# A change to a kernel

A Trainium2 kernel in raw Bass. Each change is traced through the code before it is run; then its result is given, and at the end why.

## The inputs

The reference program's inputs, by name, type and shape:

~~~text
L0_attn_x: float32 [2, 512, 256]
L0_attn_ln_gamma: float32 [256]
L0_attn_ln_beta: float32 [256]
L0_attn_expand: float32 [1088, 256]
L0_attn_project: float32 [256, 512]
L0_attn_pos_mult: float32 []
L0_ffn_router_w: float32 [32, 256]
L0_ffn_expert_bias: float32 [32]
L0_ffn_gate_w: float32 [32, 128, 256]
L0_ffn_up_w: float32 [32, 128, 256]
L0_ffn_down_w: float32 [32, 256, 128]
L0_ffn_shared_gate_w: float32 [128, 256]
L0_ffn_shared_up_w: float32 [128, 256]
L0_ffn_shared_down_w: float32 [256, 128]
~~~

## The kernel

This version passes the check below. Parts that the changes do not touch are left out, as marked.

~~~python
from contextlib import ExitStack
from itertools import islice
import concourse.bass as bass
from concourse import mybir
F32 = mybir.dt.float32
F16 = mybir.dt.float16
I32 = mybir.dt.int32
U32 = mybir.dt.uint32
ALU = mybir.AluOpType
ACT = mybir.ActivationFunctionType
AX = mybir.AxisListType.X
P = 128
B, S, D = 2, 512, 256
T = B * S // P
TB = S // P
DC = D // P
QK = D // 8
LOC = D
E, I, K = 32, 128, 4
EW = E + 1
SLOTS = 64
NEG = -1.0e30
EPS = 1e-5
ALPHA = 7.0
LN2 = 0.6931471805599453
AHEAD = 8
RING = 3
SQ_UP = 50
LN_EXP_SET = 6
UP = 64.0
WE = 2 * 2 * I + D
C_ID, C_LT, C_ONE, C_IOTA = 0, P, 2 * P, 3 * P
C_REL, C_MASK = 4 * P, 4 * P + S
C_TOK = C_MASK + S
C_PID = C_TOK + T
C_TRI = C_PID + 1
NCONST = C_TRI + 2 * E
X_Q, X_K = 0, QK
X_LIN, X_PRE, X_VAL = 2 * QK, 2 * QK + LOC, 2 * QK + 2 * LOC
NEXP = 2 * QK + 4 * D
def attn_moe_program(nc, x, consts, small, rbias, expand, project, router, experts, out):
    x1_dram = nc.dram_tensor("x1_rows", [B * S, D], F32)
    y_dram = nc.dram_tensor("slot_rows", [SLOTS * P, D], F32)
    with ExitStack() as ctx:
        def sb(name, shape, dt=F32):
            return ctx.enter_context(nc.sbuf_tensor(name, shape, dt))
        def sem(name):
            return ctx.enter_context(nc.semaphore(name))
        bank = [ctx.enter_context(nc.psum_tensor(f"bank{n}", [P, 512], F32)) for n in range(8)]
        w_hi = sb("w_hi", [P, EW * WE], F16)
        w_lo = sb("w_lo", [P, EW * WE], F16)
        w_in = sb("w_in", [P, RING, WE])
        cst = sb("cst", [P, NCONST])
# ... lines 54 to 60 left out
        x1 = z_sb
        hT = sb("hT", [P, DC, B * S])
        x1T = hT
        qT = sb("qT", [QK, B * S])
        kT = sb("kT", [QK, B * S])
# ... lines 66 to 80 left out
        pb = sb("pb", [P, 8])
        sc16 = sb("sc16", [P, 4 * P], F16)
        lg = sb("lg", [P, T, E])
        ra = sb("ra", [P, T, E])
        re_ = sb("re_", [P, T, E])
        rb = sb("rb", [P, T, E])
        rc = sb("rc", [P, T, E])
        score = sb("score", [P, T, E])
        sel = sb("sel", [P, T, E])
        top = sb("top", [P, T, 8])
        topi = sb("topi", [P, T, 8], U32)
        topf = sb("topf", [P, T, K], F16)
        oh = sb("oh", [P, T, K, E], F16)
        prod = cst[:, C_REL:C_REL + T * K * E].rearrange("p (t k e) -> p t k e", t=T, k=K)
        pk = sb("pk", [P, T, K])
        psum_k = sb("psum_k", [P, T, 2])
        ntile_i = sb("ntile_i", [P, E], I32)
        ntile_j = sb("ntile_j", [P, E], I32)
        ntile = sb("ntile", [P, E])
        ntd = sb("ntd", [E, E])
        ntcol = sb("ntcol", [E, 1])
        base = sb("base", [P, E])
        ends = sb("ends", [P, E])
        posb = sb("posb", [P, T, E])
        slot_f = sb("slot_f", [P, T * K])
        slot_i = sb("slot_i", [P, T * K], I32)
        slot_t = sb("slot_t", [P, 2, T * K], I32)
        slot_r = sb("slot_r", [P, 2, T * K], F16)
        te_col = sb("te_col", [P, 1])
        te_row = sb("te_row", [1, SLOTS], I32)
        token = sb("token", [P, SLOTS], I32)
        ohr = ex_w[:, :, :].rearrange("p c n -> p (c n)")[:, 0:T * K * P // 2].bitcast(F16).rearrange("p (r n) -> p r n", n=T * K)
        idt = gl[:, :, :].rearrange("p a n -> p (a n)").bitcast(F16).rearrange("p (s n) -> p s n", n=T * K)
        xg = val
        y_sb = hT[:, 0, :].rearrange("p (a n) -> p a n", a=4)
        work = x_sb[:, :, :].rearrange("p t d -> p (t d)")
        def pair(at, width, dt=F32):
            both = work[:, at:at + 2 * width]
            return (both if dt == F32 else both.bitcast(dt)).rearrange("p (a n) -> p a n", a=2)
        xT, gu = pair(0, D, F16), pair(2 * D, 2 * I)
        sg, hh, hTs = pair(4 * D, I), pair(4 * D + 2 * I, I), pair(4 * D + 4 * I, P, F16)
        shared = locT[:, :, :].rearrange("p c (t d) -> p (c t) d", d=D)
        yg = w_hi[:, 0:2 * T * K * D].bitcast(F32).rearrange("p (j d) -> p j d", d=D)
        acc = s_sb[:, :, 0:D]
        fin = p_sb[:, :, 0:D]
        ident = cst[:, C_ID:C_ID + P]
        before16 = sc16[:, P:2 * P]
        ones16 = sc16[:, 2 * P:3 * P]
        iota16 = sc16[:, 3 * P:4 * P]
        ld_x = [sem(f"ld_x{b}") for b in range(B)]
        ld_c = sem("ld_c")
        ld_s = sem("ld_s")
        ld_id = sem("ld_id")
        ld_b = sem("ld_b")
        ld_ex = sem("ld_ex")
        ld_val = sem("ld_val")
        ld_pj = sem("ld_pj")
        ld_w = [sem(f"ld_w{n}") for n in range(RING)]
        whi_ready = sem("whi_ready")
        wlo_ready = sem("wlo_ready")
        vec = sem("vec")
        act_ = sem("act_")
        consts_ready = sem("consts_ready")
        var_ready = sem("var_ready")
        rstd_ready = sem("rstd_ready")
        z_ready = sem("z_ready")
        zt_done = sem("zt_done")
        h_ready = sem("h_ready")
        ex_done = sem("ex_done")
        qk_ready = sem("qk_ready")
        gelu_ready = sem("gelu_ready")
        geglu_ready = sem("geglu_ready")
        pos_ready = sem("pos_ready")
        sc_done = sem("sc_done")
# ... lines 155 to 185 left out
        slots_ready = sem("slots_ready")
        gath = [sem(f"gath{n}") for n in range(AHEAD)]
        xt_done = sem("xt_done")
        xth_ready = sem("xth_ready")
        xt_ready = sem("xt_ready")
        gu_done = sem("gu_done")
# ... lines 192 to 194 left out
        ht_done = sem("ht_done")
        hth_ready = sem("hth_ready")
        ht_ready = sem("ht_ready")
        dn_done = sem("dn_done")
        y_ready = sem("y_ready")
        y_stored = [sem(f"y_stored{n}") for n in range(4)]
        yg_in = [sem(f"yg_in{t}") for t in range(T)]
# ... lines 202 to 206 left out
        JOBS = 6 + TB
        def released(n):
            b, j = divmod(n, JOBS)
            if j < 2:
                return qk_ready, 2 * b + j + 1
            if j in (2, 4):
                return gelu_ready, 6 * b + j // 2
            return geglu_ready, 6 * b + (j // 2 if j < 6 else j - 3)
        x_rows = x.rearrange("b (t p) d -> p (b t) d", p=P)
        out_rows = out.rearrange("b (t p) d -> p (b t) d", p=P)
        x1_rows = x1_dram.ap().rearrange("(t p) d -> t p d", p=P)
        y_rows = y_dram.ap()
        ST = SLOTS + T
        LAG_PT, LAG_AV, LAG_PJ, LAG_FIN, LAG_XT, LAG_LG = 1, 2, 3, 4, 5, 6
        @block.sync
        def _(sp):
            sp.dma_start(x_sb[:, 0:TB, :], x_rows[:, 0:TB, :]).then_inc(ld_x[0], 16)
            sp.dma_start(cst[:, 0:P], consts[:, 0:P]).then_inc(ld_id, 16)
            sp.dma_start(sml[:, :], small).then_inc(ld_s, 16)
            sp.dma_start(ex_w[:, :, 0:X_VAL], expand[:, :, 0:X_VAL]).then_inc(ld_ex, 16)
            sp.dma_start(x_sb[:, TB:T, :], x_rows[:, TB:T, :]).then_inc(ld_x[1], 16)
            sp.dma_start(ex_w[:, :, X_VAL:NEXP], expand[:, :, X_VAL:NEXP]).then_inc(ld_val, 16)
            sp.dma_start(cst[:, P:NCONST], consts[:, P:NCONST]).then_inc(ld_c, 16)
            sp.dma_start(bias_e[:, :], rbias.to_broadcast([P, E])).then_inc(ld_b, 16)
            sp.dma_start(pj_w[:, :, :], project).then_inc(ld_pj, 16)
            sp.dma_start(rt_w[:, :, :], router).then_inc(ld_pj, 16)
            for e in range(RING):
                sp.dma_start(w_in[:, e, :], experts[:, e, :]).then_inc(ld_w[e], 16)
            with sp.Fori(1, EW // RING) as n:
                for j in range(RING):
                    sp.wait_ge(wlo_ready, RING * n + (j - RING + 1))
                    sp.dma_start(w_in[:, j, :], experts[:, bass.ds(RING * n + j, 1), :].rearrange("p o w -> p (o w)")).then_inc(ld_w[j], 16)
            for t in range(T):
                sp.wait_ge(x1_ready, t + 1)
                sp.dma_start(x1_rows[t], x1[:, t, :]).then_inc(x1_stored, 16)
            with sp.Fori(0, SLOTS // 4) as n:
                for j in range(4):
                    sp.wait_ge(y_ready, 4 * n + (j + 1))
                    sp.dma_start(y_rows[bass.ds(n * (4 * P) + j * P, P), :], y_sb[:, j, :]).then_inc(y_stored[j], 16)
            for t in range(T):
                sp.wait_ge(fin_ready, t + 1)
                sp.dma_start(out_rows[:, t, :], fin[:, t % 2, :]).then_inc(out_stored[t % 2], 16)
            for n in range(2):
                sp.wait_ge(out_stored[n], 16 * T // 2)
        @block.gpsimd
        def _(pool):
            pool.wait_ge(consts_ready, 1)
            pool.wait_ge(ex_done, 2 * JOBS)
            pool.tensor_copy(ohr[:, :, :], iota16.unsqueeze(2).to_broadcast([P, P, T * K])).then_inc(counted, 1)
            pool.wait_ge(exp_ready, T)
            pool.tensor_copy(idt[:, :, :], iota16[:, 0:SLOTS].unsqueeze(2).to_broadcast([P, SLOTS, T * K])).then_inc(counted, 1)
            pool.wait_ge(x1_stored, 16 * T)
            pool.wait_ge(token_ready, 1)
            for m in range(SLOTS):
                if m >= AHEAD:
                    pool.wait_ge(xt_done, m - AHEAD + 1)
                pool.indirect_dma_start(
                    xg[:, m % AHEAD, :], None, x1_dram.ap(),
                    bass.IndirectOffsetOnAxis(ap=token[:, m:m + 1], axis=0)).then_inc(gath[m % AHEAD], 16)
            pool.wait_ge(slots_ready, 1)
            for j in range(4):
                pool.wait_ge(y_stored[j], 16 * SLOTS // 4)
            for t in range(T):
                for k in range(K):
                    n = t * K + k
                    pool.indirect_dma_start(
                        yg[:, n, :], None, y_rows,
                        bass.IndirectOffsetOnAxis(ap=slot_i[:, n:n + 1], axis=0)).then_inc(yg_in[t], 16)
        @block.tensor
        def _(pe):
            def turn_z(b):
                for c in range(DC):
                    for i in range(TB):
                        t = b * TB + i
                        pe.wait_ge(z_ready, t + 1)
                        mm = pe.transpose(bank[2 * b + c][:, i * P:(i + 1) * P],
                                          z_sb[:, t, c * P:(c + 1) * P], ident)
                    mm.then_inc(zt_done, 1)
            def expand_mm(n, rows, parts, lhs, rhs):
                if n >= 4:
                    pe.wait_ge(*released(n - 4))
                for c in range(DC):
                    mm = pe.matmul(bank[4 + n % 4][0:parts, 0:rows], lhs(c), rhs(c),
                                   start=(c == 0), stop=(c == DC - 1))
                mm.then_inc(ex_done, 1)
            pe.wait_ge(ld_id, 16)
            turn_z(0)
            for b in range(B):
# ... lines 295 to 297 left out
                n = b * JOBS
                for j, (at, width) in enumerate([(X_Q, QK), (X_K, QK), (X_PRE, P), (X_LIN, P),
                                                 (X_PRE + P, P), (X_LIN + P, P)]):
                    expand_mm(n + j, S, width, lambda c: ex_w[:, c, at:at + width], lambda c: hT[:, c, toks])
                if b == 0:
                    turn_z(1)
                pe.wait_ge(ld_val, 16)
                for i in range(TB):
                    t = b * TB + i
                    expand_mm(n + 6 + i, 2 * D, P, lambda c: hT[:, c, t * P:(t + 1) * P],
                              lambda c: ex_w[:, c, X_VAL:X_VAL + 2 * D])
            def scores(t):
                b, i = divmod(t, TB)
                pe.wait_ge(qk_ready, 2 * (b + 1))
                if t >= 2:
                    pe.wait_ge(smax_ready, t - 1)
                pe.matmul(bank[t % 2][:, 0:(i + 1) * P], qT[:, t * P:(t + 1) * P],
                          kT[:, b * S:b * S + (i + 1) * P], start=True, stop=True).then_inc(sc_done, 1)
            def turn_probs(t):
                pe.wait_ge(p_ready, t + 1)
                if t >= 1:
                    pe.wait_ge(pt_ready, t)
                for j in range(t % TB + 1):
                    mm = pe.transpose(bank[2][:, j * P:(j + 1) * P], p_sb[:, t % 2, j * P:(j + 1) * P], ident)
                mm.then_inc(pt_done, 1)
            def attend(t):
# ... lines 324 to 326 left out
                if t == 0:
                    pe.wait_ge(*released(2 * JOBS - 4))
                else:
                    pe.wait_ge(at_ready, t)
                for v in range(2):
# ... lines 332 to 335 left out
            def project_mm(t):
                pe.wait_ge(at_ready, t + 1)
                pe.wait_ge(ld_pj, 32)
                if t == 0:
                    pe.wait_ge(*released(2 * JOBS - 3))
                else:
                    pe.wait_ge(y1_ready, t)
                for c in range(2 * DC):
                    lhs = locT[:, c, t * P:(t + 1) * P] if c < DC else aT[:, t % 2, (c - DC) * P:(c - DC + 1) * P]
                    mm = pe.matmul(bank[5][:, 0:D], lhs, pj_w[:, c, :], start=(c == 0), stop=(c == 2 * DC - 1))
                mm.then_inc(pj_done, 1)
            def turn_x1(t):
                pe.wait_ge(x1_ready, t + 1)
                if t == 0:
                    pe.wait_ge(*released(2 * JOBS - 2))
                else:
                    pe.wait_ge(x1t_ready, t)
                for c in range(DC):
                    mm = pe.transpose(bank[6][:, c * P:(c + 1) * P], x1[:, t, c * P:(c + 1) * P], ident)
                mm.then_inc(x1t_done, 1)
            def logits(t):
                b, i = divmod(t, TB)
                pe.wait_ge(x1t_ready, t + 1)
                if t == 0:
                    pe.wait_ge(*released(2 * JOBS - 1))
                for c in range(DC):
                    mm = pe.matmul(bank[7 if b else 3][:, i * E:(i + 1) * E], x1T[:, c, t * P:(t + 1) * P],
                                   rt_w[:, c, :], start=(c == 0), stop=(c == DC - 1))
                mm.then_inc(lg_done, 1)
            for s in range(T + LAG_LG):
                for lag, stage in ((0, scores), (LAG_LG, logits), (LAG_XT, turn_x1), (LAG_PJ, project_mm),
                                   (LAG_AV, attend), (LAG_PT, turn_probs)):
                    if 0 <= s - lag < T:
                        stage(s - lag)
            XT, GU, HT, DN = (2, 7), (3, 4), (5, 6), (0, 1)
            def turn_rows(m, j, arrived):
                if isinstance(m, int) and m >= SLOTS:
                    rows = x1[:, m - SLOTS, :]
                else:
                    pe.wait_ge(gath[j % AHEAD], arrived)
                    rows = xg[:, j % AHEAD, :]
                for c in range(DC):
                    mm = pe.transpose(bank[XT[j % 2]][:, c * P:(c + 1) * P], rows[:, c * P:(c + 1) * P], ident)
                mm.then_inc(xt_done, 1)
            def three(dst, xs, ws):
                n = len(xs)
                for c in range(n):
                    for a_, b_ in ((0, 0), (0, 1), (1, 0)):
                        mm = pe.matmul(dst, xs[c][a_], ws[c][b_], start=(c == 0 and a_ + b_ == 0),
                                       stop=(c == n - 1 and a_ == 1))
                return mm
            def gate_up_mm(m, j, w):
                pe.wait_ge(xt_ready, m + 1)
                xs = [[xT[:, j % 2, (part * DC + c) * P:(part * DC + c + 1) * P] for part in range(2)] for c in range(DC)]
                three(bank[GU[j % 2]][:, 0:2 * I], xs, w[0:DC]).then_inc(gu_done, 1)
            def turn_h(m, j):
                pe.wait_ge(hh_ready, m + 1)
                pe.transpose(bank[HT[j % 2]][:, 0:P], hh[:, j % 2, :], ident).then_inc(ht_done, 1)
            def down_mm(m, j, w):
                pe.wait_ge(ht_ready, m + 1)
                three(bank[DN[j % 2]][:, 0:D], [[hTs[:, j % 2, part * P:(part + 1) * P] for part in range(2)]],
                      w[DC:DC + 1]).then_inc(dn_done, 1)
            def rank_mm(half):
                pe.wait_ge(oh_ready, half + 1)
                if half == 0:
                    pe.wait_ge(smax_ready, T - 1)
                for t in range(half * TB, (half + 1) * TB):
                    for k in range(K):
                        first = t == 0 and k == 0
                        n = T - t
                        rhs = oh[:, t, k, :].unsqueeze(1).to_broadcast([P, n, E])
                        pe.matmul(bank[0][:, (t + 1) * E:(T + 1) * E], ones16, rhs,
                                  start=first, stop=False, skip_group_check=True)
                        mm = pe.matmul(bank[0][:, t * E:(t + 1) * E], before16, oh[:, t, k, :],
                                       start=False, stop=(t == T - 1 and k == K - 1), skip_group_check=True)
                if half == 1:
                    mm.then_inc(pos_done, 1)
            def starts_mm():
                pe.wait_ge(ntcol_ready, 1)
                pe.wait_ge(smax_ready, T)
                pe.matmul(bank[1][:, 0:2 * E], ntcol[:, :].to_broadcast([E, P]), cst[0:E, C_TRI:C_TRI + 2 * E],
                          start=True, stop=True).then_inc(start_done, 1)
            def tile_experts_mm():
                pe.wait_ge(te_ready, 1)
                pe.matmul(bank[1][0:1, 0:P], te_col[:, :], ident, start=True, stop=True).then_inc(ter_done, 1)
            def token_list_mm():
                pe.wait_ge(ohr_ready, 1)
                for n in range(T * K):
                    if n % K == 0:
                        pe.wait_ge(idt_ready, n // K + 1)
                    mm = pe.matmul(bank[0][:, 0:SLOTS], ohr[:, :, n], idt[:, :, n],
                                   start=(n == 0), stop=(n == T * K - 1))
                mm.then_inc(list_done, 1)
            rank_mm(0)
            rank_mm(1)
            starts_mm()
            tile_experts_mm()
            token_list_mm()
            pe.wait_ge(te_loaded, 1)
            pe.wait_ge(wlo_ready, EW)
            pe.wait_ge(at_ready, T)
            pe.wait_ge(r_dve, 6)
            pe.wait_ge(token_ready, 1)
            def parts_at(e):
                return [[w[:, bass.ds(e + c * 2 * I, D)] for w in (w_hi, w_lo)] for c in range(DC + 1)]
            def weights_of(first, m, back, count):
                _, es = nc.values_load_multi_w_load_instructions(
                    te_row[0:1, bass.ds(m - back, back + count)], engines=[mybir.EngineType.PE],
                    min_val=0, max_val=(E - 1) * WE,
                    skip_runtime_bounds_check_because="the experts' numbers were bounded where they were counted")
                return {first - back + i: parts_at(e) for i, e in enumerate(es)}
            def step(m, j, weights, arrived):
                whole = not isinstance(m, int)
                if whole or m + 1 < ST:
                    turn_rows(m + 1, j + 1, arrived[(j + 1) // AHEAD])
                if whole or 2 <= m < ST + 2:
                    turn_h(m - 2, j + 2)
                if whole or m < ST:
                    gate_up_mm(m, j, weights[j])
                if whole or m >= 3:
                    down_mm(m - 3, j + 1, weights[j - 3])
            turn_rows(0, 0, 16)
            ws = weights_of(0, 0, 0, AHEAD)
            for m in range(AHEAD):
                step(m, m, ws, [16, 32])
            with pe.Fori(1, SLOTS // AHEAD - 1) as n:
                ws = weights_of(0, AHEAD * n, 4, AHEAD)
                arrived = [pe.snap(16 * n + 16), pe.snap(16 * n + 32)]
                for j in range(AHEAD):
                    step(AHEAD * n + j, j, ws, arrived)
            ws = weights_of(SLOTS - AHEAD, SLOTS - AHEAD, 4, AHEAD)
            for m in range(SLOTS, ST):
                ws[m] = parts_at(E * WE)
            for m in range(SLOTS - AHEAD, ST + 3):
                step(m, m, ws, {(m + 1) // AHEAD: 16 * SLOTS // AHEAD})
        @block.vector
        def _(dve):
            steps = [0]
            def link(ins):
                steps[0] += 1
                ins.then_inc(vec, 1)
                dve.wait_ge(vec, steps[0])
            def polish(cols):
                v, r, a, c = mv[:, cols, 1:2], rs[:, cols].unsqueeze(2), nt[:, cols, 0:1], nt[:, cols, 1:2]
                link(dve.scalar_tensor_tensor(out=a, in0=v, scalar=EPS, in1=r, op0=ALU.add, op1=ALU.mult))
                link(dve.scalar_tensor_tensor(out=c, in0=a, scalar=-0.5, in1=r, op0=ALU.mult, op1=ALU.mult))
                link(dve.scalar_tensor_tensor(out=r, in0=c, scalar=1.5, in1=r, op0=ALU.add, op1=ALU.mult))
            def split_lo(e):
                dve.wait_ge(whi_ready, e + 1)
                cols = slice(e * WE, (e + 1) * WE)
                dve.scalar_tensor_tensor(out=w_lo[:, cols], in0=w_in[:, e % RING, :], scalar=UP, in1=w_hi[:, cols],
                                         op0=ALU.mult, op1=ALU.subtract).then_inc(wlo_ready, 1)
            for b in range(B):
                dve.wait_ge(ld_x[b], 16)
                for t in range(b * TB, (b + 1) * TB):
                    ins = dve.bn_stats(bst[:, t, :], x_sb[:, t, :])
                link(ins)
                for t in range(b * TB, (b + 1) * TB):
                    ins = dve.bn_aggr(mv[:, t, :], bst[:, t, :])
                ins.then_inc(var_ready, 1)
                dve.wait_ge(rstd_ready, b + 1)
                dve.wait_ge(var_ready, b + 1)
                polish(slice(b * TB, (b + 1) * TB))
                for t in range(b * TB, (b + 1) * TB):
                    dve.tensor_scalar(z_sb[:, t, :], x_sb[:, t, :], mv[:, t, 0:1], rs[:, t:t + 1],
                                      ALU.subtract, ALU.mult).then_inc(z_ready, 1)
            dve.wait_ge(ld_id, 16)
            dve.wait_ge(ld_c, 16)
# ... lines 504 to 524 left out
            def row_max(t):
                i = t % TB
                w = (i + 1) * P
                dve.wait_ge(sc_done, t + 1)
                if t >= 2:
                    dve.wait_ge(exp_ready, t - 1)
                link(dve.tensor_tensor_reduce(s_sb[:, t % 2, 0:w], bank[t % 2][:, 0:w], bmat[:, S - w:S], 1.0,
                                              3.0 * NEG, ALU.add, ALU.max, mxs[:, t, 0:1]))
                dve.tensor_scalar(mxs[:, t, 1:2], mxs[:, t, 0:1], -1.0, None, ALU.mult).then_inc(smax_ready, 1)
            def normalize_probs(t):
                w = (t % TB + 1) * P
                dve.wait_ge(exp_ready, t + 1)
                link(dve.reciprocal(mxs[:, t, 3:4], mxs[:, t, 2:3]))
                dve.tensor_scalar(p_sb[:, t % 2, 0:w], p_sb[:, t % 2, 0:w], mxs[:, t, 3:4], None,
                                  ALU.mult).then_inc(p_ready, 1)
            def residual(t):
                dve.wait_ge(pj_done, t + 1)
                if t >= 2:
                    dve.wait_ge(x1_ready, t - 1)
                link(dve.scalar_tensor_tensor(out=y1[:, t % 2, :], in0=x_sb[:, t, :], scalar=2.0,
                                              in1=bank[5][:, 0:D], op0=ALU.mult, op1=ALU.add))
                link(dve.bn_stats(bst[:, t, :], y1[:, t % 2, :]))
                dve.bn_aggr(mv[:, t, :], bst[:, t, :]).then_inc(y1_ready, 1)
            def finish_x1(t):
                dve.wait_ge(rstd2_ready, t + 1)
                polish(slice(t, t + 1))
                dve.wait_ge(zt_done, B * DC)
                dve.tensor_scalar(x1[:, t, :], y1[:, t % 2, :], mv[:, t, 0:1], rs[:, t:t + 1],
                                  ALU.subtract, ALU.mult).then_inc(x1_ready, 1)
            def half(h):
                ts = slice(h * TB, (h + 1) * TB)
                return [b[:, ts, :] for b in (lg, ra, re_, rb, rc, score, sel)]
            def logits_out(h):
                l = half(h)[0]
                dve.wait_ge(lg_done, (h + 1) * TB)
                dve.tensor_copy(l, bank[7 if h else 3][:, 0:TB * E].rearrange("p (t e) -> p t e", e=E)).then_inc(r_dve, 1)
            def one_plus(h):
                l, a, e, u, d, q, c = half(h)
                dve.wait_ge(r_act, 3 * h + 1)
                dve.tensor_scalar(u, e, 1.0, None, ALU.add).then_inc(r_dve, 1)
                dve.wait_ge(r_dve, 3 * h + 2)
                link(dve.scalar_tensor_tensor(out=d, in0=u, scalar=-1.0, in1=e, op0=ALU.add, op1=ALU.subtract))
            def softplus(h):
                l, a, e, u, d, q, c = half(h)
                dve.wait_ge(r_act, 3 * h + 2)
                link(dve.scalar_tensor_tensor(out=a, in0=l, scalar=0.0, in1=a, op0=ALU.max, op1=ALU.add))
                link(dve.tensor_tensor(a, a, d, ALU.subtract))
                dve.tensor_scalar(a, a, 2.0 ** -110, None, ALU.max).then_inc(r_dve, 1)
            def root(h):
                l, a, e, u, d, q, c = half(h)
                dve.wait_ge(r_dve, 3 * h + 3)
                dve.wait_ge(r_act, 3 * h + 3)
                link(dve.tensor_tensor(e, a, u, ALU.mult))
                link(dve.scalar_tensor_tensor(out=d, in0=e, scalar=-0.5, in1=u, op0=ALU.mult, op1=ALU.mult))
                link(dve.scalar_tensor_tensor(out=q, in0=d, scalar=1.5, in1=e, op0=ALU.add, op1=ALU.mult))
            def greatest(h):
                l, a, e, u, d, q, c = half(h)
                link(dve.tensor_tensor(c, q, bias_e[:, :].unsqueeze(1).to_broadcast([P, TB, E]), ALU.add))
                for t in range(h * TB, (h + 1) * TB):
                    ins = dve.max(top[:, t, :], sel[:, t, :])
                link(ins)
# ... lines 586 to 595 left out
            def chosen_scores(h):
                ts = slice(h * TB, (h + 1) * TB)
                dve.wait_ge(oh_ready, h + 1)
                link(dve.tensor_tensor(prod[:, ts, :, :], oh[:, ts, :, :],
                                       score[:, ts, :].unsqueeze(2).to_broadcast([P, TB, K, E]), ALU.mult))
                link(dve.tensor_reduce(pk[:, ts, :], prod[:, ts, :, :], AX, ALU.add))
            def shares():
                link(dve.tensor_reduce(psum_k[:, :, 0:1], pk[:, :, :], AX, ALU.add))
                link(dve.tensor_scalar(psum_k[:, :, 0:1], psum_k[:, :, 0:1], 1e-20, None, ALU.add))
                link(dve.reciprocal(psum_k[:, :, 1:2], psum_k[:, :, 0:1]))
                link(dve.tensor_tensor(pk[:, :, :], pk[:, :, :], psum_k[:, :, 1:2].to_broadcast([P, T, K]), ALU.mult))
            def count_tiles():
                dve.wait_ge(pos_done, 1)
                link(dve.tensor_scalar(ntile_i[:, :], bank[0][:, T * E:(T + 1) * E], float(P - 1), None, ALU.add))
                link(dve.tensor_scalar(ntile_j[:, :], ntile_i[:, :], 7, None, ALU.logical_shift_right))
                link(dve.tensor_copy(ntile[:, :], ntile_j[:, :]))
                dve.tensor_tensor_reduce(ntd[:, :], ntile[0:E, :], ident[0:E, 0:E], 1.0, 0.0, ALU.mult, ALU.add,
                                         ntcol[:, :]).then_inc(ntcol_ready, 1)
            def tile_experts():
                dve.wait_ge(start_done, 1)
                dve.tensor_scalar(base[:, :], bank[1][:, 0:E], float(P), None, ALU.mult)
                link(dve.tensor_copy(ends[:, :], bank[1][:, E:2 * E]))
                link(dve.tensor_scalar(ends[:, :], ends[:, :], cst[:, C_PID:C_PID + 1], None, ALU.is_le, ALU.add,
                                       accum_out=te_col[:, :]))
                dve.tensor_scalar(te_col[:, :], te_col[:, :], float(E - 1), None, ALU.min).then_inc(te_ready, 1)
            def find_slots():
                link(dve.tensor_tensor(posb[:, :, :], bank[0][:, 0:T * E].rearrange("p (t e) -> p t e", e=E),
                                       base[:, :].unsqueeze(1).to_broadcast([P, T, E]), ALU.add))
                link(dve.tensor_tensor(prod[:, :, :, :], oh[:, :, :, :],
                                       posb[:, :, :].unsqueeze(2).to_broadcast([P, T, K, E]), ALU.mult))
                link(dve.tensor_reduce(slot_f[:, :].rearrange("p (t k) -> p t k", k=K), prod[:, :, :, :], AX, ALU.add))
                link(dve.tensor_copy(slot_i[:, :], slot_f[:, :]))
                dve.tensor_scalar(slot_t[:, 0, :], slot_i[:, :], 7, None, ALU.logical_shift_right)
                link(dve.tensor_scalar(slot_t[:, 1, :], slot_i[:, :], P - 1, None, ALU.bitwise_and))
                dve.tensor_copy(slot_r[:, :, :], slot_t[:, :, :]).then_inc(slotr_ready, 1)
                dve.wait_ge(slotr_ready, 1)
            def expert_rows():
                dve.wait_ge(ter_done, 1)
                dve.tensor_scalar(te_row[:, :], bank[1][0:1, 0:SLOTS], float(WE), None, ALU.mult).then_inc(te_loaded, 1)
            def list_operands():
                dve.wait_ge(counted, 2)
                dve.tensor_tensor(idt[:, :, :], idt[:, :, :],
                                  slot_r[:, 0, :].unsqueeze(1).to_broadcast([P, SLOTS, T * K]), ALU.is_equal).then_inc(tile1h_ready, 1)
                dve.tensor_tensor(ohr[:, :, :], ohr[:, :, :],
                                  slot_r[:, 1, :].unsqueeze(1).to_broadcast([P, P, T * K]), ALU.is_equal).then_inc(ohr_ready, 1)
            def token_list():
                dve.wait_ge(list_done, 1)
                dve.tensor_copy(token[:, :], bank[0][:, 0:SLOTS]).then_inc(token_ready, 1)
            def low_xT(m, j):
                dve.wait_ge(xth_ready, m + 1)
                dve.tensor_tensor(xT[:, j % 2, D:2 * D], bank[(2, 7)[j % 2]][:, 0:D], xT[:, j % 2, 0:D],
                                  ALU.subtract).then_inc(xt_ready, 1)
            def clip(m, j):
                dve.wait_ge(gu_done, m + 1)
                dve.tensor_scalar(gu[:, j % 2, :], bank[(3, 4)[j % 2]][:, 0:2 * I], ALPHA * UP, -ALPHA * UP,
                                  ALU.min, ALU.max).then_inc(clipped, 1)
            def low_hT(m, j):
                dve.wait_ge(hth_ready, m + 1)
                dve.tensor_tensor(hTs[:, j % 2, P:2 * P], bank[(5, 6)[j % 2]][:, 0:P], hTs[:, j % 2, 0:P],
                                  ALU.subtract).then_inc(ht_ready, 1)
            def gate_times_up(m, j):
                dve.wait_ge(silu_ready, m + 1)
                dve.tensor_tensor(hh[:, j % 2, :], sg[:, j % 2, :], gu[:, j % 2, I:2 * I], ALU.mult).then_inc(hh_ready, 1)
            for s in range(T + LAG_LG):
                if 0 <= s - LAG_FIN < T:
                    finish_x1(s - LAG_FIN)
                if s == TB + LAG_LG:
                    one_plus(0)
                for e in islice(experts_left, int(s >= 2)):
                    split_lo(e)
                if 0 <= s - 1 < T:
                    normalize_probs(s - 1)
                if 0 <= s - LAG_PJ < T:
                    residual(s - LAG_PJ)
                if s < T:
                    row_max(s)
                for e in islice(experts_left, int(s >= 1)):
                    split_lo(e)
                if s == TB + LAG_LG - 1:
                    logits_out(0)
                if s == TB + LAG_LG:
                    softplus(0)
                if s == TB + LAG_LG + 1:
                    root(0)
            dve.wait_ge(consts_ready, 1)
            dve.wait_ge(ld_b, 16)
            greatest(0)
            logits_out(1)
            one_hots(0)
            one_plus(1)
            softplus(1)
            root(1)
            greatest(1)
            one_hots(1)
            chosen_scores(1)
            count_tiles()
            tile_experts()
            find_slots()
            expert_rows()
            list_operands()
            token_list()
            chosen_scores(0)
            shares()
            dve.drain().then_inc(slots_ready, 1)
            def step(m, j):
                whole = not isinstance(m, int)
                if whole or m + 1 < ST:
                    low_xT(m + 1, j + 1)
                if whole or 1 <= m < ST + 1:
                    gate_times_up(m - 1, j + 1)
                if whole or m < ST:
                    clip(m, j)
                if whole or 2 <= m:
                    low_hT(m - 2, j)
            low_xT(0, 0)
            step(0, 0)
            step(1, 1)
            with dve.Fori(1, ST // 2 - 1) as n:
                for j in range(2):
                    step(2 * n + j, j)
            for m in range(ST - 2, ST + 2):
                step(m, m)
            def combine(t):
                dve.wait_ge(yg_in[t], 16 * K)
                if t >= 2:
                    dve.wait_ge(fin_ready, t - 1)
                a = acc[:, t % 2, :]
                link(dve.scalar_tensor_tensor(out=a, in0=yg[:, t * K, :], scalar=pk[:, t, 0:1], in1=shared[:, t, :],
                                              op0=ALU.mult, op1=ALU.add))
                for k in range(1, K):
                    link(dve.scalar_tensor_tensor(out=a, in0=yg[:, t * K + k, :], scalar=pk[:, t, k:k + 1], in1=a,
                                                  op0=ALU.mult, op1=ALU.add))
                link(dve.tensor_tensor(a, a, x1[:, t, :], ALU.add))
                link(dve.bn_stats(bst[:, t, :], a))
                dve.bn_aggr(mv[:, t, :], bst[:, t, :]).then_inc(var3_ready, 1)
            def finish(t):
                dve.wait_ge(var3_ready, t + 1)
                dve.wait_ge(rstd3_ready, t + 1)
                polish(slice(t, t + 1))
                if t >= 2:
                    dve.wait_ge(out_stored[t % 2], 16 * (t // 2))
                dve.tensor_scalar(fin[:, t % 2, :], acc[:, t % 2, :], mv[:, t, 0:1], rs[:, t:t + 1],
                                  ALU.subtract, ALU.mult).then_inc(fin_ready, 1)
            for t in range(T + 1):
                if t < T:
                    combine(t)
                if t >= 1:
                    finish(t - 1)
        @block.scalar
        def _(act):
            steps = [0]
            def link(ins):
                steps[0] += 1
                ins.then_inc(act_, 1)
                act.wait_ge(act_, steps[0])
            def rstd(cols, ready):
                r = rs[:, cols].unsqueeze(2)
                act.activation(r, mv[:, cols, 1:2], ACT.Ln, bias=EPS).then_inc(act_, 1)
                steps[0] += 1
                act.wait_ge(act_, steps[0])
                act.activation(r, r, ACT.Exp, scale=-0.5).then_inc(ready, 1)
            def load_ln_exp():
                act.add_instruction(mybir.InstLoadActFuncSet(
                    act_func_set_id=LN_EXP_SET, name=nc.get_next_instruction_name(), engine=mybir.EngineType.Activation))
            def split_hi(e):
                act.wait_ge(ld_w[e % RING], 16 * (e // RING + 1))
                act.activation(w_hi[:, e * WE:(e + 1) * WE], w_in[:, e % RING, :], ACT.Copy, scale=UP).then_inc(whi_ready, 1)
            def copy_hT(b):
                for c in range(DC):
                    act.wait_ge(zt_done, b * DC + c + 1)
                    act.activation(hT[:, c, b * S:(b + 1) * S], bank[2 * b + c][:, :], ACT.Identity,
                                   bias=sml[:, DC + c:DC + c + 1], scale=sml[:, c:c + 1]).then_inc(h_ready, 1)
            load_ln_exp()
# ... lines 769 to 778 left out
            for b in range(B):
                n = b * JOBS
                cols = slice(b * S, (b + 1) * S)
                act.wait_ge(ex_done, n + 1)
                act.activation(qT[:, cols], bank[4 + n % 4][0:QK, :], ACT.Copy, scale=float(QK) ** -0.5).then_inc(qk_ready, 1)
                split_hi(next(experts_left))
                act.wait_ge(ex_done, n + 2)
                act.activation(kT[:, cols], bank[4 + (n + 1) % 4][0:QK, :], ACT.Copy).then_inc(qk_ready, 1)
                split_hi(next(experts_left))
                for c in range(2):
# ... lines 789 to 804 left out
            def exps(t):
                w = (t % TB + 1) * P
                act.wait_ge(smax_ready, t + 1)
                if t >= 2:
                    act.wait_ge(pt_done, t - 1)
                act.activation(p_sb[:, t % 2, 0:w], s_sb[:, t % 2, 0:w], ACT.Exp, bias=mxs[:, t, 1:2],
                               accum_out=mxs[:, t, 2:3]).then_inc(exp_ready, 1)
            def copy_pT(t):
                w = (t % TB + 1) * P
                act.wait_ge(pt_done, t + 1)
                if t >= 1:
                    act.wait_ge(av_done, t)
                act.activation(pT[:, 0:w], bank[2][:, 0:w], ACT.Copy).then_inc(pt_ready, 1)
            def copy_aT(t):
                act.wait_ge(av_done, t + 1)
                if t >= 2:
                    act.wait_ge(pj_done, t - 1)
                act.activation(aT[:, t % 2, :], bank[4][:, 0:D], ACT.Copy).then_inc(at_ready, 1)
            def rstd2(t):
                act.wait_ge(y1_ready, t + 1)
                rstd(slice(t, t + 1), rstd2_ready)
            def copy_x1T(t):
                act.wait_ge(x1t_done, t + 1)
                act.wait_ge(ex_done, 2 * JOBS)
                act.activation(x1T[:, :, t * P:(t + 1) * P], bank[6][:, 0:D].rearrange("p (c n) -> p c n", c=DC),
                               ACT.Copy).then_inc(x1t_ready, 1)
            def exp_of_logits(h):
                ts = slice(h * TB, (h + 1) * TB)
                act.wait_ge(r_dve, 3 * h + 1)
                link(act.activation(ra[:, ts, :], lg[:, ts, :], ACT.Abs))
                act.activation(re_[:, ts, :], ra[:, ts, :], ACT.Exp, scale=-1.0).then_inc(r_act, 1)
            def ln_of_sum(h):
                ts = slice(h * TB, (h + 1) * TB)
                act.wait_ge(r_dve, 3 * h + 2)
                act.activation(ra[:, ts, :], rb[:, ts, :], ACT.Ln).then_inc(r_act, 1)
            def inverse_root(h):
                ts = slice(h * TB, (h + 1) * TB)
                act.wait_ge(r_dve, 3 * h + 3)
                link(act.activation(rb[:, ts, :], ra[:, ts, :], ACT.Ln, scale=2.0 ** SQ_UP))
                act.activation(rb[:, ts, :], rb[:, ts, :], ACT.Exp, scale=-0.5, bias=0.5 * SQ_UP * LN2).then_inc(r_act, 1)
            for s in range(T + LAG_LG):
                for lag, stage in ((LAG_XT, copy_x1T), (None, split_hi), (LAG_PJ, rstd2), (LAG_AV, copy_aT),
                                   (LAG_PT, copy_pT), (0, exps), (None, split_hi)):
                    if lag is None:
                        for e in islice(experts_left, int(s >= 1)):
                            stage(e)
                    elif 0 <= s - lag < T:
                        stage(s - lag)
                if s == TB + LAG_LG - 1:
                    exp_of_logits(0)
                if s == TB + LAG_LG:
                    ln_of_sum(0)
                if s == TB + LAG_LG + 1:
                    inverse_root(0)
            exp_of_logits(1)
            ln_of_sum(1)
            inverse_root(1)
            act.wait_ge(tile1h_ready, 1)
            for t in range(T):
                part = idt[:, :, t * K:(t + 1) * K]
                act.activation(part, part, ACT.Copy, scale=cst[:, C_TOK + t:C_TOK + t + 1]).then_inc(idt_ready, 1)
            def high_xT(m, j):
                act.wait_ge(xt_done, m + 1)
                act.activation(xT[:, j % 2, 0:D], bank[(2, 7)[j % 2]][:, 0:D], ACT.Copy).then_inc(xth_ready, 1)
            def silu(m, j):
                act.wait_ge(clipped, m + 1)
                act.activation(sg[:, j % 2, :], gu[:, j % 2, 0:I], ACT.Silu, scale=1.0 / UP).then_inc(silu_ready, 1)
            def high_hT(m, j):
                act.wait_ge(ht_done, m + 1)
                act.activation(hTs[:, j % 2, 0:P], bank[(5, 6)[j % 2]][:, 0:P], ACT.Copy).then_inc(hth_ready, 1)
            def copy_y(m, j):
                if isinstance(m, int) and m >= SLOTS:
                    dst = shared[:, m - SLOTS, :]
                else:
                    if not (isinstance(m, int) and m < 4):
                        act.wait_ge(y_stored[j % 4], 16 * (m // 4) if isinstance(m, int) else 4 * m - 4 * (j % 4))
                    dst = y_sb[:, j % 4, :]
                act.wait_ge(dn_done, m + 1)
                act.activation(dst, bank[j % 2][:, 0:D], ACT.Copy, scale=1.0 / (UP * UP)).then_inc(y_ready, 1)
            def step(m, j):
                whole = not isinstance(m, int)
                if whole or m + 1 < ST:
                    high_xT(m + 1, j + 1)
                if whole or 1 <= m < ST + 1:
                    silu(m - 1, j + 1)
                if whole or m >= 4:
                    copy_y(m - 4, j)
                if whole or 2 <= m < ST + 2:
                    high_hT(m - 2, j + 2)
            high_xT(0, 0)
            for m in range(8):
                step(m, m)
            with act.Fori(2, SLOTS // 4) as n:
                for j in range(4):
                    step(4 * n + j, j)
            for m in range(SLOTS, ST + 4):
                step(m, m)
            load_ln_exp()
            for t in range(T):
                act.wait_ge(var3_ready, t + 1)
                rstd(slice(t, t + 1), rstd3_ready)
def _constants(np):
    c = np.zeros((P, NCONST), np.float32)
    p = np.arange(P)[:, None]
    n = np.arange(P)[None, :]
    c[:, C_ID:C_ID + P] = p == n
    c[:, C_LT:C_LT + P] = p < n
    c[:, C_ONE:C_ONE + P] = 1.0
    c[:, C_IOTA:C_IOTA + P] = n
    rel = np.arange(S)[None, :] - (S - P) - p
    c[:, C_REL:C_REL + S] = np.minimum(rel, 0)
    c[:, C_MASK:C_MASK + S] = np.where(rel > 0, NEG, 0.0)
    c[:, C_TOK:C_TOK + T] = np.arange(T)[None, :] * P + p
    c[:, C_PID:C_PID + 1] = p
    e = np.arange(E)[None, :]
    c[:, C_TRI:C_TRI + E] = p < e
    c[:, C_TRI + E:C_TRI + 2 * E] = p <= e
    return c
def kernel(**inputs):
    import numpy as np
    import concourse.bacc as bacc
    from concourse.bass_utils import run_bass_kernel_spmd as run
    a = {k: np.asarray(v) for k, v in inputs.items()}
    def chunked(w, lead):
        return w.T.reshape(lead, P, w.shape[0]).transpose(1, 0, 2)
    ex = a["L0_attn_expand"]
    loc, value = 2 * QK, 2 * QK + LOC
    pre = 2 * QK + 2 * D
    ex = np.concatenate([ex[0:2 * QK], ex[loc:loc + D], ex[pre:pre + D], ex[value:value + D], ex[pre + D:pre + 2 * D]])
    gate = np.concatenate([a["L0_ffn_gate_w"], a["L0_ffn_shared_gate_w"][None]])
    up = np.concatenate([a["L0_ffn_up_w"], a["L0_ffn_shared_up_w"][None]])
    dn = np.concatenate([a["L0_ffn_down_w"], a["L0_ffn_shared_down_w"][None]])
    gu = np.concatenate([gate, up], axis=1)
    gu = gu.transpose(2, 0, 1).reshape(DC, P, EW, 2 * I).transpose(1, 2, 0, 3).reshape(P, EW, 2 * 2 * I)
    small = np.concatenate([a["L0_attn_ln_gamma"].reshape(DC, P).T, a["L0_attn_ln_beta"].reshape(DC, P).T,
                            np.broadcast_to(a["L0_attn_pos_mult"].reshape(1, 1), (P, 1))], axis=1)
    arrays = {
# ... lines 942 to 947 left out
        "router": chunked(a["L0_ffn_router_w"], DC),
        "experts": np.concatenate([gu, dn.transpose(2, 0, 1)], axis=2),
    }
    arrays = {k: np.ascontiguousarray(v) for k, v in arrays.items()}
    nc = bacc.Bacc("TRN2", target_bir_lowering=False, num_devices=1)
    args = {k: nc.dram_tensor(f"in_{k}", v.shape, mybir.dt.from_np(v.dtype), kind="ExternalInput").ap()
            for k, v in arrays.items()}
    args["out"] = nc.dram_tensor("out_0", (B, S, D), F32, kind="ExternalOutput").ap()
    attn_moe_program(nc, **args)
    r = run(nc, [{f"in_{k}": v for k, v in arrays.items()}], core_ids=[0])
    return r.results[0]["out_0"]
~~~

## The check

Each version is built for the chip and then run in the instruction-level simulator with its race detector on. The run must end, and the outputs must be finite and agree with the reference within bounds. A version can fail by a data race, a semaphore race, a deadlock, NaN or inf, wrong values, a read of memory that it has not written, or a refusal by the build. The simulator fills memory that was never written with NaN and refuses most reads of bytes that still belong to an earlier tile.

## Change 1, to the kernel above

~~~diff
--- before.py
+++ after.py
@@ -113,12 +113,12 @@
         idt = gl[:, :, :].rearrange("p a n -> p (a n)").bitcast(F16).rearrange("p (s n) -> p s n", n=T * K)
         xg = val
         y_sb = hT[:, 0, :].rearrange("p (a n) -> p a n", a=4)
+        xT = hT[:, 1, :].bitcast(F16).rearrange("p (a n) -> p a n", a=4)
         work = x_sb[:, :, :].rearrange("p t d -> p (t d)")
-        def pair(at, width, dt=F32):
-            both = work[:, at:at + 2 * width]
-            return (both if dt == F32 else both.bitcast(dt)).rearrange("p (a n) -> p a n", a=2)
-        xT, gu = pair(0, D, F16), pair(2 * D, 2 * I)
-        sg, hh, hTs = pair(4 * D, I), pair(4 * D + 2 * I, I), pair(4 * D + 4 * I, P, F16)
+        def ring(at, count, width):
+            return work[:, at:at + count * width].rearrange("p (a n) -> p a n", a=count)
+        gu, sg, hh = ring(0, 2, 2 * I), ring(4 * I, 2, I), ring(6 * I, 2, I)
+        hTs = work[:, 8 * I:8 * I + 4 * P].bitcast(F16).rearrange("p (a n) -> p a n", a=4)
         shared = locT[:, :, :].rearrange("p c (t d) -> p (c t) d", d=D)
         yg = w_hi[:, 0:2 * T * K * D].bitcast(F32).rearrange("p (j d) -> p j d", d=D)
         acc = s_sb[:, :, 0:D]
@@ -386,14 +386,16 @@
                 return mm
             def gate_up_mm(m, j, w):
                 pe.wait_ge(xt_ready, m + 1)
-                xs = [[xT[:, j % 2, (part * DC + c) * P:(part * DC + c + 1) * P] for part in range(2)] for c in range(DC)]
+                xs = [[xT[:, j % 4, (part * DC + c) * P:(part * DC + c + 1) * P] for part in range(2)] for c in range(DC)]
                 three(bank[GU[j % 2]][:, 0:2 * I], xs, w[0:DC]).then_inc(gu_done, 1)
             def turn_h(m, j):
                 pe.wait_ge(hh_ready, m + 1)
                 pe.transpose(bank[HT[j % 2]][:, 0:P], hh[:, j % 2, :], ident).then_inc(ht_done, 1)
             def down_mm(m, j, w):
+                if isinstance(m, int) and m >= ST - 2:
+                    pe.wait_ge(y_ready, m - 1)
                 pe.wait_ge(ht_ready, m + 1)
-                three(bank[DN[j % 2]][:, 0:D], [[hTs[:, j % 2, part * P:(part + 1) * P] for part in range(2)]],
+                three(bank[DN[j % 2]][:, 0:D], [[hTs[:, j % 4, part * P:(part + 1) * P] for part in range(2)]],
                       w[DC:DC + 1]).then_inc(dn_done, 1)
             def rank_mm(half):
                 pe.wait_ge(oh_ready, half + 1)
@@ -446,15 +448,16 @@
                 return {first - back + i: parts_at(e) for i, e in enumerate(es)}
             def step(m, j, weights, arrived):
                 whole = not isinstance(m, int)
-                if whole or m + 1 < ST:
-                    turn_rows(m + 1, j + 1, arrived[(j + 1) // AHEAD])
                 if whole or 2 <= m < ST + 2:
                     turn_h(m - 2, j + 2)
                 if whole or m < ST:
                     gate_up_mm(m, j, weights[j])
-                if whole or m >= 3:
-                    down_mm(m - 3, j + 1, weights[j - 3])
+                if whole or m + 2 < ST:
+                    turn_rows(m + 2, j + 2, arrived[(j + 2) // AHEAD])
+                if whole or m >= 4:
+                    down_mm(m - 4, j, weights[j - 4])
             turn_rows(0, 0, 16)
+            turn_rows(1, 1, 16)
             ws = weights_of(0, 0, 0, AHEAD)
             for m in range(AHEAD):
                 step(m, m, ws, [16, 32])
@@ -466,8 +469,8 @@
             ws = weights_of(SLOTS - AHEAD, SLOTS - AHEAD, 4, AHEAD)
             for m in range(SLOTS, ST):
                 ws[m] = parts_at(E * WE)
-            for m in range(SLOTS - AHEAD, ST + 3):
-                step(m, m, ws, {(m + 1) // AHEAD: 16 * SLOTS // AHEAD})
+            for m in range(SLOTS - AHEAD, ST + 4):
+                step(m, m, ws, {(m + 2) // AHEAD: 16 * SLOTS // AHEAD})
         @block.vector
         def _(dve):
             steps = [0]
@@ -643,7 +646,7 @@
                 dve.tensor_copy(token[:, :], bank[0][:, 0:SLOTS]).then_inc(token_ready, 1)
             def low_xT(m, j):
                 dve.wait_ge(xth_ready, m + 1)
-                dve.tensor_tensor(xT[:, j % 2, D:2 * D], bank[(2, 7)[j % 2]][:, 0:D], xT[:, j % 2, 0:D],
+                dve.tensor_tensor(xT[:, j % 4, D:2 * D], bank[(2, 7)[j % 2]][:, 0:D], xT[:, j % 4, 0:D],
                                   ALU.subtract).then_inc(xt_ready, 1)
             def clip(m, j):
                 dve.wait_ge(gu_done, m + 1)
@@ -651,7 +654,7 @@
                                   ALU.min, ALU.max).then_inc(clipped, 1)
             def low_hT(m, j):
                 dve.wait_ge(hth_ready, m + 1)
-                dve.tensor_tensor(hTs[:, j % 2, P:2 * P], bank[(5, 6)[j % 2]][:, 0:P], hTs[:, j % 2, 0:P],
+                dve.tensor_tensor(hTs[:, j % 4, P:2 * P], bank[(5, 6)[j % 2]][:, 0:P], hTs[:, j % 4, 0:P],
                                   ALU.subtract).then_inc(ht_ready, 1)
             def gate_times_up(m, j):
                 dve.wait_ge(silu_ready, m + 1)
@@ -699,21 +702,22 @@
             dve.drain().then_inc(slots_ready, 1)
             def step(m, j):
                 whole = not isinstance(m, int)
-                if whole or m + 1 < ST:
-                    low_xT(m + 1, j + 1)
                 if whole or 1 <= m < ST + 1:
-                    gate_times_up(m - 1, j + 1)
+                    gate_times_up(m - 1, j + 3)
+                if whole or 2 <= m:
+                    low_hT(m - 2, j + 2)
                 if whole or m < ST:
                     clip(m, j)
-                if whole or 2 <= m:
-                    low_hT(m - 2, j)
+                if whole or m + 2 < ST:
+                    low_xT(m + 2, j + 2)
             low_xT(0, 0)
-            step(0, 0)
-            step(1, 1)
-            with dve.Fori(1, ST // 2 - 1) as n:
-                for j in range(2):
-                    step(2 * n + j, j)
-            for m in range(ST - 2, ST + 2):
+            low_xT(1, 1)
+            for m in range(4):
+                step(m, m)
+            with dve.Fori(1, ST // 4 - 1) as n:
+                for j in range(4):
+                    step(4 * n + j, j)
+            for m in range(ST - 4, ST + 2):
                 step(m, m)
             def combine(t):
                 dve.wait_ge(yg_in[t], 16 * K)
@@ -865,13 +869,13 @@
                 act.activation(part, part, ACT.Copy, scale=cst[:, C_TOK + t:C_TOK + t + 1]).then_inc(idt_ready, 1)
             def high_xT(m, j):
                 act.wait_ge(xt_done, m + 1)
-                act.activation(xT[:, j % 2, 0:D], bank[(2, 7)[j % 2]][:, 0:D], ACT.Copy).then_inc(xth_ready, 1)
+                act.activation(xT[:, j % 4, 0:D], bank[(2, 7)[j % 2]][:, 0:D], ACT.Copy).then_inc(xth_ready, 1)
             def silu(m, j):
                 act.wait_ge(clipped, m + 1)
                 act.activation(sg[:, j % 2, :], gu[:, j % 2, 0:I], ACT.Silu, scale=1.0 / UP).then_inc(silu_ready, 1)
             def high_hT(m, j):
                 act.wait_ge(ht_done, m + 1)
-                act.activation(hTs[:, j % 2, 0:P], bank[(5, 6)[j % 2]][:, 0:P], ACT.Copy).then_inc(hth_ready, 1)
+                act.activation(hTs[:, j % 4, 0:P], bank[(5, 6)[j % 2]][:, 0:P], ACT.Copy).then_inc(hth_ready, 1)
             def copy_y(m, j):
                 if isinstance(m, int) and m >= SLOTS:
                     dst = shared[:, m - SLOTS, :]
@@ -883,21 +887,22 @@
                 act.activation(dst, bank[j % 2][:, 0:D], ACT.Copy, scale=1.0 / (UP * UP)).then_inc(y_ready, 1)
             def step(m, j):
                 whole = not isinstance(m, int)
-                if whole or m + 1 < ST:
-                    high_xT(m + 1, j + 1)
+                if whole or m >= 5:
+                    copy_y(m - 5, j + 3)
                 if whole or 1 <= m < ST + 1:
-                    silu(m - 1, j + 1)
-                if whole or m >= 4:
-                    copy_y(m - 4, j)
+                    silu(m - 1, j + 3)
                 if whole or 2 <= m < ST + 2:
                     high_hT(m - 2, j + 2)
+                if whole or m + 2 < ST:
+                    high_xT(m + 2, j + 2)
             high_xT(0, 0)
-            for m in range(8):
+            high_xT(1, 1)
+            for m in range(12):
                 step(m, m)
-            with act.Fori(2, SLOTS // 4) as n:
+            with act.Fori(3, SLOTS // 4) as n:
                 for j in range(4):
                     step(4 * n + j, j)
-            for m in range(SLOTS, ST + 4):
+            for m in range(SLOTS, ST + 5):
                 step(m, m)
             load_ln_exp()
             for t in range(T):
~~~

### Trace

1. Hunks in order.
- Layout: `xT` moves from `x_sb` into `hT[:, 1, :]` with 4 slots. `gu`, `sg`, `hh` keep 2 slots at new offsets in `work`, and `hTs` gets 4 slots.
- PE bodies: `gate_up_mm` reads `xT[j % 4]`. `down_mm` reads `hTs[j % 4]` and gains a `y_ready` wait for m >= ST - 2.
- PE step: order is now turn_h(m-2), gate_up(m), turn_rows(m+2), down(m-4). `turn_rows(1, 1, 16)` is added and the tail runs to ST + 4.
- DVE: slots modulo 4. Step is gate_times_up(m-1), low_hT(m-2), clip(m), low_xT(m+2), and the Fori unrolls by 4.
- ACT: slots modulo 4. Step is copy_y(m-5), silu(m-1), high_hT(m-2), high_xT(m+2). Fori is (3, 16) and the tail runs to ST + 5.

2. Sizes. `hT[:, 1, :]` is B*S = 1024 fp32 = 2048 fp16; four slots give 512 = 2*D each, which fits `D:2 * D`. `work` has 8*256 = 2048 fp32: gu 0..511, sg 512..767, hh 768..1023, hTs 1024..1535 = 1024 fp16 = 4 slots of 256 = 2P. They are disjoint and inside. No allocation grows.

3. Who else owns `hT[:, 1, :]`? It is `x1T` chunk 1, read last by PE `logits`. The first new write is `high_xT(0)` on ACT behind `act.wait_ge(xt_done, 1)`, raised by a transpose that PE issues after every logits matmul; the Trainium skill's tensor engine page says matmuls complete in program order. `y_sb` is chunk 0 only. ACT's own `copy_x1T` writes are complete by then: PE waits for their `x1t_ready` in `logits`, ahead of that transpose.
The `x_sb` bytes are read last by `residual` on DVE. `clip(0)` follows on DVE, after the `link` wait on `vec` that covers that read, and `high_hT(0)` on ACT comes behind clip, silu, gate_times_up and turn_h. Ordered.

4. Trip ranges, with ST = 72.
- PE: 0..7, Fori(1,7) gives 8..55, then 56..75. down(m-4) covers 0..71, turn_h with m < 74 covers 0..71, and turn_rows covers 0, 1 and then 2..71.
- DVE: 0..3, Fori(1,17) gives 4..67, then 68..73. low_hT covers 0..71, gate_times_up 0..71, low_xT 0, 1, 2..71.
- ACT: 0..11, Fori(3,16) gives 12..63, then 64..76. copy_y covers 0..71; in the Fori k = 7..58, all below SLOTS.
Every count ends at 72.

5. Slot indices. In the ACT loop m = 4n + j: k = m-5 is j+3 modulo 4, m-2 is j+2, m-1 is j+3. The DVE loop is identical. On PE m = 8n + j, so m-4 is j modulo 4. All match modulo 4, hence modulo 2 for the banks.

6. `copy_y` waits: the dynamic value is `4 * m - 4 * (j % 4)`. For n = 3, j = 0: k = 7, passed j = 3, giving 28 - 12 = 16 = 16*(7//4). For n = 15, j = 3: k = 58, passed j = 6, giving 232 - 8 = 224 = 16*14. The unrolled k = 4 at m = 9 waits `y_stored[0]` at 16. Right. Store k+4 cannot start before copy_y(k+4), so no later increment can fill the wait.

7. Gather and weight indices. For j = 6 in the Fori, `arrived[1]` = 16n + 32, and row 8n + 8 needs 16(n+2): equal. First trip m = 6 uses 32 for row 8. Tail m = 56..61 looks up key (m+2)//8 = 7, which the dict holds, at 128; from m = 62 the key also exists and the value is unused because the row is >= SLOTS. Weights: `back` = 4 gives keys -4..7 and j-4 starts at -4. The tail has keys 52..63 plus 64..71, and m = 56 reads 52. Fine. Gather g waits for xt_done g-7 before reusing xg, so looking two rows ahead stays within eight.

8. XT banks: turn_rows(m+2) overwrites the bank of row m. gate_up(m) just before it waits `xt_ready` m+1, raised by low_xT(m), itself behind high_xT(m). Both reads are over. Rows 0 and 1 use banks 2 and 7; `r_dve` 6 covers `logits_out(1)` on bank 7. Row 0's bank 2 was last read by copy_pT, earlier on ACT than the `copy_aT` behind `at_ready` T.

9. xT slot: high_xT(k) overwrites what gate_up(k-4) read. It waits for turn_rows(k), issued at PE step k-2, after gate_up(k-4). low_xT(k) follows high_xT(k).

10. GU banks: gate_up(m) must follow clip(m-2). It waits for low_xT(m), which sits in DVE step m-2 after clip(m-2). For m = 71 low_xT(71) is in step 69 after clip(69). Closed for all m.

11. gu, sg, hh with only two slots.
- clip(m) overwrites what silu(m-2) read; gate_times_up(m-1) earlier in the same DVE step waits silu_ready m. It also overwrites what gate_times_up(m-2) read; low_hT(m-2) earlier in the same DVE step waits for high_hT(m-2), behind turn_h(m-2), which waited hh_ready m-1.
- silu(k) overwrites sg read by gate_times_up(k-2), DVE step k-1; it waits clip(k), DVE step k.
- gate_times_up(k) overwrites hh read by turn_h(k-2). Chain: silu(k), clip(k), gate_up(k) at PE step k, behind turn_h(k-2) in that step.
The same-engine read of gu by gate_times_up goes through `clipped` and `silu_ready`, so clip's write has completed.

12. HT banks: turn_h(k) waits gate_times_up(k), DVE step k+1, after low_hT(k-2) in step k, which waited for high_hT(k-2). hTs slot: high_hT(k) waits turn_h(k) at PE step k+2, past down(k-4) at PE step k. The hi half that low_hT(k-4) read is likewise released.

13. DN banks: is down(k) ordered after copy_y(k-2)? down(k) sits in PE step k+4, after turn_h(k+2), which waits hh_ready k+3, so silu(k+2), ACT step k+3. There copy_y(k-2) comes first, and the PSUM page of the Trainium skill calls ScalarE strict FIFO. Trips: k = 2 needs copy_y(0), ACT step 5, ahead of silu(4). k = 69 is PE step 73 with turn_h(71); silu(71) is in ACT step 72 after copy_y(67). At k = 70 turn_h no longer exists, and ht_ready 71 only reaches ACT step 72, while copy_y(68) is in step 73. The new wait `y_ready, m - 1` = 69 is exactly copy_y(68)'s increment; k = 71 waits 70. The gap is filled.

14. Deadlock? PE step m needs DVE up to m-1. ACT step m needs PE up to m, whose turn_h(m-2) needs DVE m-1. DVE step m needs ACT m and PE m. No edge points forward. At the tail, down(70) in PE step 74 needs copy_y(68), which needs down(68) in PE step 72. At the start, high_xT(0), (1) need only turn_rows(0), (1). `copy_y` needs SP's store of a tile copied four earlier. No cycle.

15. The yg gathers overwrite w_hi columns 0..16383 after all 64 stores. The shared expert starts at 32*768 = 24576, and the routed down(63) precedes its own store. The later copy of y does not disturb this.

16. The lines of `attend` that are left out touch only buffers used before this phase; nothing printed makes them meet the moved ones. Operands stay legal: 4-byte PSUM reads and fp16 SBUF outputs, with bitcasts on contiguous row slices. The riskiest access is down_mm's overwrite of banks 0 and 1 in the tail, closed by `pe.wait_ge(y_ready, m - 1)`; next is `xT` over `x1T`, closed by `xt_done`. Arithmetic is unchanged, so the forecast is a pass.

Verdict before the run: it passes the check (chance of passing: 90 in 100).

### Result

The version passed the check.

## Why change 1 passed

A near version failed with a data race:

~~~text
PsumBankConflict: PSUM bank conflict (core 0): PE WRITE(bank0) and the earlier Activation READ(bank0) both use PSUM bank 0, partitions 0-31, and nothing orders them: the earlier instruction is Activation instruction #410 and engine PE is only synchronized with Activation instructions through #409.
Prior Instruction I-3443 : ACT Activation wait:S[dn_done]>=69 out=[dt.float32@locT_set+1024:[[2048, 128], [1, 256]]] in=[dt.float32@bank0_set:[[512, 128], [1, 256]], 0, 0.000244140625, 0] func=ActivationFunctionType.Copy  update:S[y_ready]++1
[cut]
~~~

From that version to this one:

~~~diff
--- before.py
+++ after.py
@@ -393,4 +393,6 @@
                 pe.transpose(bank[HT[j % 2]][:, 0:P], hh[:, j % 2, :], ident).then_inc(ht_done, 1)
             def down_mm(m, j, w):
+                if isinstance(m, int) and m >= ST - 2:
+                    pe.wait_ge(y_ready, m - 1)
                 pe.wait_ge(ht_ready, m + 1)
                 three(bank[DN[j % 2]][:, 0:D], [[hTs[:, j % 4, part * P:(part + 1) * P] for part in range(2)]],
~~~

The easiest place to break is `down_mm`, which alternates between banks 0 and 1. `down_mm(k)` rewrites the bank that `copy_y(k-2)` reads. Up to k = 69 the order is incidental: `turn_h(k+2)` comes earlier in the same PE step. It waits for `hh_ready`, which depends on `silu(k+2)` in ACT step k+3, and `copy_y(m - 5, j + 3)` stands first in that step.

At k = 70 there is no `turn_h(72)`. The remaining wait, `pe.wait_ge(ht_ready, m + 1)`, reaches back only to `high_hT(70)` in ACT step 72, while `copy_y(68)` is in step 73. At k = 71 the gap repeats with `copy_y(69)`.

The added `pe.wait_ge(y_ready, m - 1)` waits for 69 and 70, the increments of those two copies.

The near version lacks only this wait. Its message names an Activation read of bank 0 with `wait:S[dn_done]>=69` and output `locT_set+1024`. That is `copy_y(68)`, writing `shared[:, 4, :]`. The PE write is not printed by id; it is likely `down_mm(70)`. The rule comes from the message (PE and Activation on one bank with nothing ordering them) and from the Trainium skill's PSUM page, which describes such overlap as a hardware collision. A chip run is not run.

The trace in hindsight. The forecast was right. Step 13 decided it: it found the tail gap at k = 70, counted `y_ready` 69 as the increment of `copy_y(68)`, and gave 70 for k = 71. The near version's message confirms that exact gap. Step 16 rested on a guess about left-out lines of `attend`, that they "touch only buffers used before this phase"; the pass shows no conflict there in the simulator, without showing the lines. The pass also agrees with steps 3, 11, 12 and 14 on the moved buffers, the two-slot rings, the four-slot `hTs` and the absence of a deadlock in the simulated run.

To carry over. When a software pipeline's stages are reordered or deepened, check each PSUM bank's reuse in the last trips: a stage that stops issuing takes with it the wait that ordered the bank's reader before its next writer.
